# Random-feature attention, feed-forward layer, layer norms and expert-choice mixture of experts

A Trainium2 kernel in raw Bass, and a series of changes to it. Each change is traced through the code, then its result is given.

Five engine streams run side by side, those of PE, ACT, DVE and Pool made mostly of software pipelines: `layer` computes attention, the dense feed-forward part and the router per batch, and `gather`, `expert` and `scatter` carry out the expert part. SP moves inputs, logits and expert weights by DMA, PE multiplies and transposes into eight PSUM banks named `ps(0)` to `ps(7)`, and ACT and DVE evacuate them and, with Pool, normalise and split values into high and low parts. Order between engines comes only from semaphores: `after(eng, s, n)` waits until `s` has counted batch `n`, that is `n + 1`. `pipeline` unrolls the first and last iterations and puts the middle in a hardware loop, with `live` dropping batches that do not exist. Buffers made by `eb` are released by `early.close()`, and the later stages reuse their space.

## The inputs

The reference program's inputs, by name, type and shape:

~~~text
L0_attn_batch: float32 [16, 256, 128]
L0_attn_Wq: float32 [128, 128]
L0_attn_Wk: float32 [128, 128]
L0_attn_Wv: float32 [128, 128]
L0_attn_Wo: float32 [128, 128]
L0_attn_omega: float32 [128, 64]
L0_attn_W1: float32 [128, 512]
L0_attn_b1: float32 [512]
L0_attn_W2: float32 [512, 128]
L0_attn_b2: float32 [128]
L0_attn_gamma: float32 [128]
L0_attn_beta: float32 [128]
L0_ffn_router_w1: float32 [128, 128]
L0_ffn_router_w2: float32 [128, 16]
L0_ffn_w1: float32 [16, 128, 256]
L0_ffn_w2: float32 [16, 128, 256]
L0_ffn_w3: float32 [16, 256, 128]
~~~

## The kernel

This version passes the check below. Parts that the changes do not touch are left out, as marked.

~~~python
from contextlib import ExitStack
import concourse.bass as bass
from concourse import mybir
ALU = mybir.AluOpType
ACT = mybir.ActivationFunctionType
AX = mybir.AxisListType
F32 = mybir.dt.float32
F32R = mybir.dt.float32r
BF16 = mybir.dt.bfloat16
I32 = mybir.dt.int32
U32 = mybir.dt.uint32
ds = bass.ds
P = 128
INNER_EPS = 1e6
FEAT_EPS = 1e-6
LN_EPS = 1e-5
WEIGHT_EPS = 1e-9
def post_ln_block(nc, x, Wq, Wk, Wv, Wo, omega, W1, b1, W2, b2, gamma, beta,
                  router_w1, router_w2, w1, w2, w3, logits, out):
    B, S, D = x.shape
    M, DH = omega.shape
    H = D // DH
    FF = W1.shape[1]
    FC = FF // P
    E, _, EF = w1.shape
    EC = EF // P
    HID = router_w1.shape[1]
    T = S // P
    CAP = 2 * S // E
    G = B * E // P
    BG = B // G
    EQ = P // CAP
    CH = E // EQ
    SLOTS = E * CAP
    ES = B * CAP
    NF = 2 * H
    assert D == P and M == P and T == 2 and H == 2 and S == 256 and HID == P
    assert SLOTS == 512 and ES == 512 and B % 2 == 0 and E % EQ == 0 and G == 2
    SCALE = float(DH) ** -0.25
    FEAT_SCALE = float(M) ** -0.5
    with ExitStack() as ctx:
        early = ctx.enter_context(ExitStack())
        def sb(name, shape, dt=F32, stack=ctx):
            return stack.enter_context(nc.sbuf_tensor(name, shape, dt))
        def eb(name, shape, dt=F32):
            return sb(name, shape, dt, early)
        def sem(name):
            return ctx.enter_context(nc.semaphore(name))
        bank = [ctx.enter_context(nc.psum_tensor(f"bank{n}", [P, 2, 512], F32)) for n in range(4)]
        def ps(n):
            return bank[n // 2][:, n % 2, :]
# ... lines 52 to 90 left out
        wT = eb("wT", [P, 3, D])
        om_raw = eb("om_raw", [P, H, DH])
        omT = eb("omT", [P, M])
        wo = eb("wo", [P, D])
# ... lines 95 to 110 left out
        xT_l = eb("xT_l", [P, S], F32R)
        vs = [eb(f"vs{k}", [P, T, H, D + 1]) for k in range(2)]
        negmax = eb("negmax", [P, T * NF])
        feat = eb("feat", [P, T * NF, M])
# ... lines 115 to 119 left out
        y1 = eb("y1", [P, T, D])
        y = eb("y", [P, T, D])
        zhat = eb("zhat", [P, T, D])
        zT_h = eb("zT_h", [P, S], F32R)
        zT_l = eb("zT_l", [P, S], F32R)
        reluT = eb("reluT", [P, FC, S])
        resid = [eb(f"resid{k}", [P, S]) for k in range(2)]
        y2 = [eb(f"y2{k}", [P, T, D]) for k in range(2)]
        x2s = [eb(f"x2s{k}", [P, T, D]) for k in range(2)]
        rw1 = eb("rw1", [P, HID])
        rw2 = eb("rw2", [P, E])
        x2T = eb("x2T", [P, S])
        enz = eb("enz", [P, S])
        enz1 = eb("enz1", [P, S])
        sigm = eb("sigm", [P, S])
        silu = eb("silu", [P, S])
        lgs = [eb(f"lgs{k}", [E, S]) for k in range(2)]
        early.close()
        wh = [sb(f"wh{k}", [P, 2, EF], F32R) for k in range(2)]
        wl = [sb(f"wl{k}", [P, 2, EF], F32R) for k in range(2)]
        tokens = [sb(f"tokens{k}", [P, SLOTS], BF16) for k in range(2)]
        hot = [sb(f"hot{k}", [P, T, SLOTS], F32R) for k in range(2)]
        x2h = [sb(f"x2h{k}", [P, T, D], F32R) for k in range(2)]
        x2l = [sb(f"x2l{k}", [P, T, D], F32R) for k in range(2)]
        xgh = sb("xgh", [P, E, B, CAP], F32R)
# ... lines 145 to 157 left out
        s_x_all = sem("s_x_all")
        s_const = sem("s_const")
        s_sel = sem("s_sel")
        s_prep_pe = sem("s_prep_pe"); s_prep_ev = sem("s_prep_ev")
# ... lines 162 to 165 left out
        s_negmax = sem("s_negmax"); s_exp0 = sem("s_exp0"); s_exp = sem("s_exp")
        s_v = sem("s_v"); s_vs = sem("s_vs")
        s_ft0 = sem("s_ft0"); s_ft1 = sem("s_ft1"); s_feat = sem("s_feat")
        s_sc = sem("s_sc"); s_diag = sem("s_diag"); s_cross = sem("s_cross")
        s_av = sem("s_av"); s_den = sem("s_den"); s_rden = sem("s_rden"); s_y1 = sem("s_y1")
        s_y = sem("s_y"); s_st = sem("s_st"); s_mv = sem("s_mv")
        s_ve = sem("s_ve"); s_rstd = sem("s_rstd"); s_zhat = sem("s_zhat")
        s_zt = sem("s_zt"); s_zTh = sem("s_zTh"); s_zTl = sem("s_zTl")
        s_f1a = sem("s_f1a"); s_f1b = sem("s_f1b"); s_relu = sem("s_relu")
        s_f2 = sem("s_f2"); s_resid = sem("s_resid"); s_y2 = sem("s_y2")
        s_st2 = sem("s_st2"); s_mv2 = sem("s_mv2"); s_ve2 = sem("s_ve2"); s_rstd2 = sem("s_rstd2")
        s_x2 = sem("s_x2"); s_x2cp = sem("s_x2cp"); s_x2t = sem("s_x2t"); s_x2T = sem("s_x2T")
        s_hid = sem("s_hid"); s_enz = sem("s_enz"); s_enz1 = sem("s_enz1"); s_sigm = sem("s_sigm")
        s_silu = sem("s_silu"); s_lgp = sem("s_lgp"); s_lgs = sem("s_lgs")
        s_lst = [sem(f"s_lst{k}") for k in range(2)]
        s_lg = [sem(f"s_lg{g}") for g in range(G)]
        s_top = [sem(f"s_top{g}") for g in range(G)]
        s_texp = sem("s_texp"); s_lists = sem("s_lists"); s_tpe = sem("s_tpe"); s_maps = sem("s_maps")
        s_bc = sem("s_bc"); s_tokens = sem("s_tokens"); s_hot = sem("s_hot"); s_x2h = sem("s_x2h"); s_x2l = sem("s_x2l")
        s_g = sem("s_g"); s_xgh = sem("s_xgh"); s_xgl = sem("s_xgl")
        s_ew = [sem(f"s_ew{j}") for j in range(EQ)]
        s_wh = sem("s_wh"); s_wl = sem("s_wl")
        s_gv0 = sem("s_gv0"); s_gv1 = sem("s_gv1"); s_sg0 = sem("s_sg0"); s_sg1 = sem("s_sg1")
        s_h0 = sem("s_h0"); s_h1 = sem("s_h1"); s_yp = sem("s_yp"); s_ys = sem("s_ys")
        s_perm = [sem(f"s_perm{k}") for k in range(2)]
        s_cold = sem("s_cold"); s_away = sem("s_away"); s_cold2 = sem("s_cold2"); s_c = sem("s_c"); s_y3 = sem("s_y3"); s_st3 = sem("s_st3")
        s_mv3 = sem("s_mv3"); s_ve3 = sem("s_ve3"); s_rstd3 = sem("s_rstd3"); s_fin = sem("s_fin")
        s_out = [sem(f"s_out{k}") for k in range(2)]
        def after(eng, s, n):
            if isinstance(n, int) and n < 0:
                return
            eng.wait_ge(s, n + 1)
        def live(n, count):
            return not isinstance(n, int) or 0 <= n < count
        def pipeline(eng, body, count, before, behind, turn=2, lo=4):
            hi = (count - before) // turn * turn
            for i in range(-before, lo):
                body(i, i // turn, i % turn)
            with eng.Fori(lo // turn, hi // turn) as h:
                for k in range(turn):
                    body(h * turn + k, h, k)
            for i in range(hi, count + behind):
                body(i, i // turn, i % turn)
        CHOICE = (B - 2) // 2 * 2 + 1
        block = ctx.enter_context(nc.Block())
        @block.sync
        def _(sp):
            x_t = x.rearrange("b (t p) d -> b p t d", p=P)
            def fixed(n):
                return n if isinstance(n, int) else sp.snap(n)
            for h in range(H):
                sp.dma_start(om_raw[:, h, :], omega).then_inc(s_ld_feat, 16)
            sp.dma_start(w_raw[:, 0, :], Wq).then_inc(s_ld_feat, 16)
            sp.dma_start(w_raw[:, 1, :], Wk).then_inc(s_ld_feat, 16)
            sp.dma_start(wf1[:], W1).then_inc(s_ld_f1, 16)
            with nc.allow_non_contiguous_dma(reason="bias and scale vectors as columns"):
                sp.dma_start(b1c[:], b1.rearrange("(c p) -> p c", p=P)).then_inc(s_ld_f1, 16)
                sp.dma_start(gam[:], gamma.rearrange("(p a) -> p a", a=1)).then_inc(s_ld_f1, 16)
                sp.dma_start(bet[:], beta.rearrange("(p a) -> p a", a=1)).then_inc(s_ld_f1, 16)
            for t in range(T):
                sp.dma_start(x_all[:, :, t * D:(t + 1) * D],
                             x[:, t * P:(t + 1) * P, :].rearrange("b p d -> p b d")).then_inc(s_x_all, 16)
            def load_expert(e, k):
                e = ds(fixed(e), 1)
                sp.dma_start(wgv[k][:, 0, :], w1[e].rearrange("e d f -> d (e f)")).then_inc(s_ew[k], 16)
                sp.dma_start(wgv[k][:, 1, :], w2[e].rearrange("e d f -> d (e f)")).then_inc(s_ew[k], 16)
                sp.dma_start(wdn[k][:], w3[e].rearrange("e (c p) d -> p (e c) d", p=P)).then_inc(s_ew[k], 16)
            def loads(i, k):
                done = fixed(i + (-1))
                sp.wait_ge(s_xt, done)
                sp.dma_start(xs[k][:], x[ds(i, 1)].rearrange("b (t p) d -> p (b t) d", p=P)).then_inc(s_xs[k], 16)
            def stores(b, k):
                done = fixed(b + 1)
                sp.wait_ge(s_lgs, done)
                sp.dma_start(logits[ds(b, 1)].rearrange("b e s -> (b e) s"), lgs[k][:]).then_inc(s_lst[k], 16)
            def rows(g):
                for k in range(2):
                    sp.wait_ge(s_lst[k], 16 * (g + 1) * (BG // 2))
                sp.dma_start(lg[:, g, :], logits[g * BG:(g + 1) * BG].rearrange("b e s -> (b e) s")).then_inc(s_lg[g], 16)
            LAG = 7
            for i in range(2, LAG + 1):
                loads(i, i % 2)
                if i == LAG:
                    stores(0, 0)
            with sp.Fori((LAG + 1) // 2, B // 2) as h:
                for k in range(2):
                    loads(sp.snap(h * 2 + k), k)
                    stores(sp.snap(h * 2 + (k - LAG)), 1 - k)
            for j in range(EQ):
                load_expert(j, j)
            for b in range(B - LAG, B):
                stores(b, b % 2)
                if b == B - LAG:
                    rows(0)
            rows(1)
            def regroup(c, j):
                k = j % 2
                chunk, done = ds(fixed(c + 0), 1), fixed(c * EQ + (j + 1))
                sp.wait_ge(s_ys, done)
                for r in range(EQ):
                    sp.dma_start(y_all[CAP * j:CAP * (j + 1), chunk, :, r, :].rearrange("p c q d -> p (c q) d"),
                                 ys[k][CAP * r:CAP * (r + 1), :, :]).then_inc(s_perm[k], 16)
            with sp.Fori(0, CH - 1) as c:
                for j in range(EQ):
                    regroup(c, j)
                    load_expert(c * EQ + (j + EQ), j)
            for j in range(EQ):
                regroup(CH - 1, j)
            with sp.Fori(0, B // 2) as h:
                for k in range(2):
                    b, done = sp.snap(h * 2 + k), sp.snap(h * 2 + (k + 1))
                    sp.wait_ge(s_fin, done)
                    sp.dma_start(out[ds(b, 1)].rearrange("b (t p) d -> p (b t) d", p=P), outs[k][:]).then_inc(s_out[k], 16)
            for k in range(2):
                sp.wait_ge(s_out[k], 16 * (B // 2))
        @block.gpsimd
        def _(pool):
            pool.memset(ident[:], 0.0).then_inc(s_const, 1)
            pool.memset(mask[:], 1.0).then_inc(s_const, 1)
            pool.memset(minus_half[:], -0.5).then_inc(s_const, 1)
            pool.memset(inner_eps[:], INNER_EPS).then_inc(s_const, 1)
            pool.memset(ln_eps[:], LN_EPS).then_inc(s_const, 1)
            for k in range(2):
                pool.memset(vs[k][:, :, :, D:D + 1], 1.0).then_inc(s_const, 1)
            pool.iota(iota_i[:], pattern=[[1, S]], base=0, channel_multiplier=0).then_inc(s_const, 1)
            pool.iota(tok_i[:], pattern=[[P, T]], base=0, channel_multiplier=1).then_inc(s_const, 1)
            pool.wait_ge(s_const, 9)
            pool.affine_select(out=ident[:], in_=ident[:], compare_op=ALU.not_equal, fill=1.0,
                               base=0, pattern=[[-1, P]], channel_multiplier=1).then_inc(s_const, 1)
            pool.affine_select(out=mask[:], in_=mask[:], compare_op=ALU.is_ge, fill=0.0,
                               base=0, pattern=[[0, T * H], [1, P]], channel_multiplier=-1).then_inc(s_const, 1)
            def inv_std(i, s_var, s_eps, s_done, q, eps):
                after(pool, s_var, i)
                pool.tensor_tensor(ve[q][:], mv[q][:, :, 1], eps[:], ALU.add).then_inc(s_eps, 1)
                after(pool, s_eps, i)
                pool.tensor_tensor(rstd[q][:], ve[q][:], minus_half[:], ALU.pow).then_inc(s_done, 1)
            def layer(i, h, k):
                if live(i, B):
                    if isinstance(i, int) and i == 0:
# ... lines 305 to 317 left out
                if live(i - 1, B):
                    after(pool, s_x2, i - 3)
                    inv_std(i - 1, s_mv2, s_ve2, s_rstd2, 1 - k, ln_eps)
            pipeline(pool, layer, B, 2, 2)
            def gather(i, h, k):
                if live(i, B):
                    after(pool, s_x2h, i)
                    after(pool, s_g, i - 2)
                    pool.tensor_tensor(x2l[k][:].rearrange("p t d -> p (t d)").unsqueeze(1), x2_all[:, ds(i, 1), :],
                                       x2h[k][:].bitcast(F32).rearrange("p t d -> p (t d)").unsqueeze(1),
                                       ALU.subtract).then_inc(s_x2l, 1)
            pipeline(pool, gather, B, 0, 0)
            def expert(e, h, j):
                if live(e, E):
                    after(pool, s_wh, e)
                    after(pool, s_gv1, e - 2)
                    pool.tensor_tensor(wl[j % 2][:], wgv[j][:], wh[j % 2][:].bitcast(F32), ALU.subtract).then_inc(s_wl, 1)
            pipeline(pool, expert, E, 0, 0, EQ)
            def scatter(i, h, k):
                if live(i, B):
                    after(pool, s_fin, i - 2)
                    inv_std(i, s_mv3, s_ve3, s_rstd3, k, ln_eps)
            pipeline(pool, scatter, B, 0, 0)
        @block.scalar
        def _(act):
# ... lines 343 to 350 left out
            act.dma_start(rw1[:], router_w1).then_inc(s_ld_r, 16)
            act.dma_start(rw2[:], router_w2).then_inc(s_ld_r, 16)
            def high_part(j, k):
                act.activation(wh[k][:], wgv[j][:], ACT.Copy).then_inc(s_wh, 1)
            def exps(i, t):
                for f in range(NF):
                    n = t * NF + f
                    op = act.activation(feat[:, n, :], ps(t)[:, f * M:(f + 1) * M], ACT.Exp, bias=negmax[:, n:n + 1])
                op.then_inc((s_exp0, s_exp)[t], 1)
            def layer(i, h, k):
                if live(i, B):
                    after(act, s_ft0, i)
# ... lines 363 to 372 left out
                if live(i + 1, B):
                    after(act, s_v, i + 1)
                    act.activation(vs[1 - k][:, :, :, 0:D], ps(6).rearrange("p (t h d) -> p t h d", t=T, h=H),
                                   ACT.Copy).then_inc(s_vs, 1)
                    after(act, s_negmax, i + 1)
# ... lines 378 to 392 left out
                if live(i - 3, B):
                    after(act, s_hid, i - 3)
                    act.activation(enz[:], ps(6)[:, 0:S], ACT.Exp, scale=-1.0).then_inc(s_enz, 1)
                if live(i + 2, B):
                    after(act, s_xt, i + 2)
                    act.activation(xT_h[:], ps(0)[:, 0:S], ACT.Copy).then_inc(s_xTh, 1)
                if live(i - 3, B):
                    after(act, s_lgp, i - 3)
                    if not isinstance(i, int) or i >= 5:
                        act.wait_ge(s_lst[1 - k], h * 16 + (16 * k - 32))
                    act.activation(lgs[1 - k][:], ps(6)[0:E, 0:S], ACT.Copy).then_inc(s_lgs, 1)
                if isinstance(i, int) and i == CHOICE:
                    row_exps(0)
            def row_exps(g):
                act.wait_ge(s_top[g], 1)
                act.activation(lg[:, g, :], lg[:, g, :], ACT.Exp, bias=nmx[:, g:g + 1],
                               accum_out=ssum[:, g:g + 1]).then_inc(s_texp, 1)
            pipeline(act, layer, B, 2, 3, lo=6)
            row_exps(1)
            for e in range(2):
                act.wait_ge(s_ew[e], 48)
                high_part(e, e)
            def gather(i, h, k):
                if live(i, B):
                    after(act, s_g, i - 2)
                    act.activation(x2h[k][:].rearrange("p t d -> p (t d)").unsqueeze(1), x2_all[:, ds(i, 1), :],
                                   ACT.Copy).then_inc(s_x2h, 1)
                    after(act, s_bc, i)
                    after(act, s_hot, i - 2)
                    act.activation(tokens[k][:], ps(k), ACT.Copy).then_inc(s_tokens, 1)
                if live(i - 1, B):
                    after(act, s_g, i - 1)
                    act.activation(xgh[:, :, ds(i - 1, 1), :].rearrange("p e b c -> p (e b) c"),
                                   ps(3 - k).rearrange("p (e c) -> p e c", e=E), ACT.Copy).then_inc(s_xgh, 1)
            act.wait_ge(s_x2cp, B)
            pipeline(act, gather, B, 0, 1)
            def expert(e, h, j):
                k = j % 2
                if live(e, E) and not (isinstance(e, int) and e < 2):
                    act.wait_ge(s_ew[j], 48 * (h + 1) if isinstance(e, int) else h * 48 + 48)
                    after(act, s_gv1, e - 2)
                    high_part(j, k)
# ... lines 435 to 443 left out
                if live(e - 1, E):
                    after(act, s_gv1, e - 1)
                    after(act, s_h1, e - 2)
                    act.activation(sg[:, 1, :], ps(2), ACT.Silu).then_inc(s_sg1, 1)
            pipeline(act, expert, E, 0, 2, EQ)
            def scatter(i, h, k):
                if live(i, B):
                    after(act, s_c, i - 2)
                    for c in range(CH // 2):
                        op = act.activation(away[k][:, c, :], iota[:], ACT.Abs, bias=minus_tok[:, ds(i * CH + (CH // 2 + c), 1)])
                    op.then_inc(s_away, 1)
                    after(act, s_away, i)
                    for c in range(CH // 2):
                        col = ds(i * CH + (CH // 2 + c), 1)
                        op = act.activation(cold[k][:, CH // 2 + c, :], away[k][:, c, :], ACT.Relu, bias=slot_w[:, col],
                                            scale=minus_w[:, col])
                    op.then_inc(s_cold2, 1)
            pipeline(act, scatter, B, 0, 0)
        @block.vector
        def _(dve):
            dve.wait_ge(s_const, 11)
            dve.tensor_reduce(m4[:], ident[:].rearrange("p (q j) -> p j q", j=EQ), AX.X, ALU.add).then_inc(s_sel, 1)
            dve.tensor_reduce(r32[:], ident[:].rearrange("p (q j) -> p q j", j=EQ), AX.X, ALU.add).then_inc(s_sel, 1)
# ... lines 467 to 477 left out
            def split(n, h, w_part):
                return w_part[:].rearrange("p (n h m) -> p n h m", n=n, h=H)[:, :, h, :]
# ... lines 480 to 495 left out
            def ffn_weights():
                dve.wait_ge(s_ld_f1, 16 * 4)
                dve.tensor_scalar(wf1_h[:], wf1[:], gam[:], None, ALU.mult).then_inc(s_f1_ev, 1)
                dve.wait_ge(s_f1_ev, 1)
                dve.scalar_tensor_tensor(wf1_l[:], wf1[:], gam[:], wf1_h[:].bitcast(F32), ALU.mult, ALU.subtract)\
                   .then_inc(s_f1_ev, 1)
                dve.wait_ge(s_f1_pe, 1)
                dve.tensor_tensor(b1s[:], ps(7)[:, 0:FC], b1c[:], ALU.add).then_inc(s_f1_ev, 1)
            def sums(src, q, s_stats):
                for t in range(T):
                    op = dve.bn_stats(stats[q][:, t, :], src[:, t, :])
                op.then_inc(s_stats, 1)
            def moments(sums_at, q, s_done):
                for t in range(T):
                    op = dve.bn_aggr(mv[q][:, t, :], stats[sums_at][:, t, :])
                op.then_inc(s_done, 1)
            def normalise(dst, src, q, s_done):
                for t in range(T):
                    op = dve.tensor_scalar(dst[:, t, :], src[:, t, :], mv[q][:, t, 0:1], rstd[q][:, t:t + 1],
                                           ALU.subtract, ALU.mult)
                op.then_inc(s_done, 1)
            def layer(i, h, k):
                if live(i + 1, B):
                    after(dve, s_proj0, i + 1)
# ... lines 520 to 522 left out
                    dve.tensor_reduce(negmax[:, NF:], ps(1).rearrange("p (f m) -> p f m", f=NF), AX.X, ALU.max,
                                      negate=True).then_inc(s_negmax, 1)
                if live(i - 1, B):
                    after(dve, s_zTh, i - 1)
# ... lines 527 to 538 left out
                if live(i - 3, B):
                    after(dve, s_enz, i - 3)
                    dve.tensor_scalar(enz1[:], enz[:], 1.0, None, ALU.add).then_inc(s_enz1, 1)
                    after(dve, s_enz1, i - 3)
                    dve.reciprocal(sigm[:], enz1[:]).then_inc(s_sigm, 1)
                    after(dve, s_sigm, i - 3)
                    dve.tensor_tensor(silu[:], ps(6)[:, 0:S], sigm[:], ALU.mult).then_inc(s_silu, 1)
                if live(i, B):
                    after(dve, s_av, i)
# ... lines 548 to 593 left out
            def step(g, ins):
                done[g] += 1
                ins.then_inc(s_top[g], 1)
                dve.wait_ge(s_top[g], done[g])
            def row_maximum(g):
                dve.wait_ge(s_lg[g], 16)
                step(g, dve.tensor_reduce(nmx[:, g:g + 1], lg[:, g, :], AX.X, ALU.max, negate=True))
            def row_softmax(g):
                dve.wait_ge(s_texp, g + 1)
                step(g, dve.reciprocal(rsum[:, g:g + 1], ssum[:, g:g + 1]))
                step(g, dve.tensor_scalar(lg[:, g, :], lg[:, g, :], rsum[:, g:g + 1], None, ALU.mult))
            def top_tokens(g):
                for r in range(CAP // 8):
                    top = val[:, g, 8 * r:8 * r + 8]
                    step(g, dve.max(top, lg[:, g, :]))
                    step(g, dve.max_index(idx[:, g, 8 * r:8 * r + 8], top, lg[:, g, :]))
                    if r < CAP // 8 - 1:
                        step(g, dve.match_replace(lg[:, g, :], top, lg[:, g, :], -1.0))
            def gather_list(g):
                step(g, dve.tensor_copy(idxf[:, g], idx[:, g]))
                dve.tensor_tensor(r3[:, g], idxf[:, g].unsqueeze(1).to_broadcast([P, E, CAP]),
                                  m16[:].unsqueeze(2).to_broadcast([P, E, CAP]), ALU.mult).then_inc(s_lists, 1)
            def slot_lists(g):
                step(g, dve.tensor_reduce(wsum[:, g:g + 1], val[:, g], AX.X, ALU.add))
                step(g, dve.tensor_scalar(wsum[:, g:g + 1], wsum[:, g:g + 1], WEIGHT_EPS, None, ALU.add))
                step(g, dve.reciprocal(wrec[:, g:g + 1], wsum[:, g:g + 1]))
                step(g, dve.tensor_scalar(wgt[:, g], val[:, g], wrec[:, g:g + 1], None, ALU.mult))
                dve.tensor_tensor(idx4[:, g], idxf[:, g].unsqueeze(1).to_broadcast([P, EQ, CAP]),
                                  m4[:].unsqueeze(2).to_broadcast([P, EQ, CAP]), ALU.mult)
                dve.tensor_tensor(wgt4[:, g], wgt[:, g].unsqueeze(1).to_broadcast([P, EQ, CAP]),
                                  m4[:].unsqueeze(2).to_broadcast([P, EQ, CAP]), ALU.mult).then_inc(s_tpe, 1)
            choice = [row_maximum, row_softmax, top_tokens, gather_list, slot_lists]
            pipeline(dve, layer, B, 2, 3)
            for part in choice[4:]:
                part(0)
            for part in choice:
                part(1)
            def gather(i, h, k):
                if live(i, B):
                    after(dve, s_tokens, i)
                    after(dve, s_g, i - 2)
                    for t in range(T):
                        op = dve.tensor_scalar(hot[k][:, t, :], tokens[k][:], tok[:, t:t + 1], None, ALU.is_equal)
                    op.then_inc(s_hot, 1)
                if live(i - 1, B):
                    after(dve, s_xgh, i - 1)
                    row = ds(i - 1, 1)
                    dve.tensor_tensor(xgl[:, :, row, :].rearrange("p e b c -> p (e b) c"),
                                      ps(3 - k).rearrange("p (e c) -> p e c", e=E),
                                      xgh[:, :, row, :].rearrange("p e b c -> p (e b) c").bitcast(F32),
                                      ALU.subtract).then_inc(s_xgl, 1)
            pipeline(dve, gather, B, 0, 1)
            dve.wait_ge(s_tpe, G + 1)
            half = B * CH
# ... lines 648 to 651 left out
            def expert(e, h, j):
                k = j % 2
                if live(e, E):
                    after(dve, s_yp, e - 2)
                    after(dve, s_sg0, e)
                    dve.tensor_tensor(hm[k][:, 0, :], sg[:, 0, :], ps(1), ALU.mult).then_inc(s_h0, 1)
                    after(dve, s_sg1, e)
                    dve.tensor_tensor(hm[k][:, 1, :], sg[:, 1, :], ps(3), ALU.mult).then_inc(s_h1, 1)
            pipeline(dve, expert, E, 0, 0, EQ)
            def cold_maps(i, k):
                after(dve, s_c, i - 2)
                for c in range(CH // 2):
                    col = ds(i * CH + c, 1)
                    op = dve.tensor_scalar(cold[k][:, c, :], iota[:], slot_tok[:, col], slot_w[:, col],
                                           ALU.is_equal, ALU.mult)
                op.then_inc(s_cold, 1)
            def scatter(i, h, k):
# ... lines 669 to 678 left out
                if live(i - 1, B):
                    after(dve, s_rstd3, i - 1)
                    if not isinstance(i, int) or i >= 3:
                        dve.wait_ge(s_out[1 - k], (h * 16 if k else h * 16 - 16))
                    normalise(outs[1 - k], y3[1 - k], 1 - k, s_fin)
                if live(i, B):
                    moments(k, k, s_mv3)
            pipeline(dve, scatter, B, 1, 1)
        @block.tensor
        def _(pe):
            pe.wait_ge(s_const, 11)
            pe.wait_ge(s_ld_feat, 16 * (2 + H))
            for n in range(2):
# ... lines 692 to 696 left out
            for n in range(2):
                for h in range(H):
                    head = slice(h * DH, (h + 1) * DH)
                    op = pe.matmul(ps(1 + h)[:, n * M:(n + 1) * M], wT[head, n, :], omT[head, :], start=True, stop=True)
            op.then_inc(s_prep_pe, 1)
            pe.wait_ge(s_vo_ev, 1)
            for h in range(H):
                head = slice(h * DH, (h + 1) * DH)
                op = pe.matmul(ps(4 + h)[:, 0:D], wT[head, 2, :], wo[head, :], start=True, stop=True)
            op.then_inc(s_vo_pe, 1)
            def transposes(dst, src, s):
                for t in range(T):
                    op = pe.transpose(dst[:, t * P:(t + 1) * P], src[:, t, :], ident[:])
                op.then_inc(s, 1)
            def features(i):
                after(pe, s_exp, i)
                for f in range(NF):
                    for t in range(T):
                        op = pe.transpose(ps(2 + f // 2)[:, f % 2 * S + t * P:f % 2 * S + (t + 1) * P],
                                          feat[:, t * NF + f, :], ident[:])
                    if f % 2:
                        op.then_inc((s_ft0, s_ft1)[f // 2], 1)
            def project(i):
                if not live(i - 1, B) and i == 0:
                    pe.wait_ge(s_prep_ev, 2 + 2 * H)
                    pe.wait_ge(s_vo_ev, 1 + 2 * H)
                after(pe, s_xTl, i)
                after(pe, s_exp, i - 1)
                after(pe, s_lgs, i - 5)
                for t in range(T):
                    tile = slice(t * P, (t + 1) * P)
                    for n, (part, wf, wvo) in enumerate(((xT_l, wfeat_h, wvo_h), (xT_h, wfeat_h, wvo_h), (xT_h, wfeat_l, wvo_l))):
                        flags = dict(start=(n == 0), stop=(n == 2))
                        op = pe.matmul(ps(t), part[:, tile], wf[:], **flags)
                        if n == 2:
                            op.then_inc((s_proj0, s_proj1)[t], 1)
                        op = pe.matmul(ps(6)[:, t * H * D:(t + 1) * H * D], part[:, tile], wvo[:], **flags)
                op.then_inc(s_v, 1)
            def qk(i):
                after(pe, s_feat, i)
                after(pe, s_x2T, i - 3)
                after(pe, s_y, i - 1)
                for h in range(H):
                    q, kf = featT[:, h, :], featT[:, H + h, :]
                    for t in range(T):
                        tile = slice(t * P, (t + 1) * P)
                        pe.matmul(ps(4)[:, (h * T + t) * P:(h * T + t + 1) * P], kf[:, tile], q[:, tile], start=True, stop=True)
                    op = pe.matmul(ps(5)[:, h * P:(h + 1) * P], kf[:, 0:P], q[:, P:S], start=True, stop=True)
                op.then_inc(s_sc, 1)
            def attend(i, k):
                after(pe, s_diag, i)
                after(pe, s_cross, i)
                after(pe, s_vs, i)
                w = D + 1
                for h in range(H):
                    pe.matmul(ps(4)[:, h * w:(h + 1) * w], diag[:, h * T, :], vs[k][:, 0, h, :], start=True, stop=True)
                for h in range(H):
                    to = ps(5)[:, h * w:(h + 1) * w]
                    pe.matmul(to, cross[:, h, :], vs[k][:, 0, h, :], start=True, stop=False)
                    op = pe.matmul(to, diag[:, h * T + 1, :], vs[k][:, 1, h, :], start=False, stop=True)
                op.then_inc(s_av, 1)
            def ffn_up(i):
                if isinstance(i, int) and i == 0:
                    pe.wait_ge(s_f1_ev, 3)
                after(pe, s_zTl, i)
                for c in range(FC):
                    to, cols = ps(2 + c // 2)[:, c % 2 * S:(c % 2 + 1) * S], slice(c * P, (c + 1) * P)
                    pe.matmul(to, wf1_h[:, cols], zT_l[:], start=True, stop=False)
                    pe.matmul(to, wf1_h[:, cols], zT_h[:], start=False, stop=False)
                    op = pe.matmul(to, wf1_l[:, cols], zT_h[:], start=False, stop=True)
                    if c % 2:
                        op.then_inc((s_f1a, s_f1b)[c // 2], 1)
            def ffn_down(i, t):
                for c in range(FC):
                    op = pe.matmul(ps(7)[:, t * D:(t + 1) * D], reluT[:, c, t * P:(t + 1) * P], wf2[:, c, :],
                                   start=(c == 0), stop=(c == FC - 1))
                if t == T - 1:
                    op.then_inc(s_f2, 1)
            def layer(i, h, k):
                if live(i, B):
                    features(i)
                if live(i - 3, B):
                    after(pe, s_x2, i - 3)
                    after(pe, s_y, i - 1) if live(i - 1, B) else None
                    transposes(ps(5), x2s[1 - k], s_x2t)
                if live(i + 1, B):
# ... lines 783 to 786 left out
                    transposes(ps(7), zhat, s_zt)
                if live(i, B):
                    qk(i)
                if live(i - 1, B):
                    ffn_up(i - 1)
                if live(i - 3, B):
                    if isinstance(i, int) and i == 3:
                        pe.wait_ge(s_ld_r, 16 * 2)
                    after(pe, s_x2T, i - 3)
                    if live(i + 1, B):
                        after(pe, s_vs, i + 1)
                    else:
                        after(pe, s_lgs, i - 4)
                    pe.matmul(ps(6)[:, 0:S], rw1[:], x2T[:], start=True, stop=True).then_inc(s_hid, 1)
                if live(i, B):
                    attend(i, k)
                if live(i - 1, B):
                    if isinstance(i, int) and i == 1:
                        pe.wait_ge(s_ld_f2, 16 * (1 + T))
                    after(pe, s_relu, i - 1)
                    ffn_down(i - 1, 0)
                    ffn_down(i - 1, 1)
                if live(i - 3, B):
                    after(pe, s_silu, i - 3)
                    pe.matmul(ps(6)[0:E, 0:S], rw2[:], silu[:], start=True, stop=True).then_inc(s_lgp, 1)
                if live(i + 2, B):
                    if isinstance(i, int):
                        pe.wait_ge(s_xs[k], 16 * (h + 2))
                    else:
                        pe.wait_ge(s_xs[k], h * 16 + 32)
                    if live(i + 1, B):
                        after(pe, s_exp0, i + 1)
                    transposes(ps(0), xs[k], s_xt)
                if isinstance(i, int) and i == -1:
                    pe.wait_ge(s_ld_f1, 16 * 4)
                    for c in range(FC):
                        op = pe.matmul(ps(7)[:, c:c + 1], wf1[:, c * P:(c + 1) * P], bet[:], start=True, stop=True)
                    op.then_inc(s_f1_pe, 1)
            pipeline(pe, layer, B, 2, 3)
            pe.wait_ge(s_lists, G)
            def gather(i, h, k):
                if live(i + 1, B):
                    n = i + 1
                    after(pe, s_tokens, i - 1)
                    g = n // BG
                    pe.matmul(ps(1 - k), lb[:, ds(n, 1), :].rearrange("p a m -> p (a m)"),
                              r3[:, ds(g, 1)].rearrange("p a e c -> p (a e c)"), start=True, stop=True).then_inc(s_bc, 1)
                if live(i, B):
                    after(pe, s_hot, i)
                    after(pe, s_x2l, i)
                    after(pe, s_xgl, i - 2)
                    for t in range(T):
                        for part in (x2l, x2h):
                            op = pe.matmul(ps(2 + k), part[k][:, t, :], hot[k][:, t, :],
                                           start=(t == 0 and part is x2l), stop=(t == T - 1 and part is x2h))
                    op.then_inc(s_g, 1)
            pipeline(pe, gather, B, 1, 0)
            pe.wait_ge(s_tpe, G)
            for g in range(G):
                cols = slice(g * P // EQ, (g + 1) * P // EQ)
                pe.matmul(ps(6)[:, cols], idx4[:, g].rearrange("p j c -> p (j c)"), r32[:], start=True, stop=True)
                op = pe.matmul(ps(7)[:, cols], wgt4[:, g].rearrange("p j c -> p (j c)"), r32[:], start=True, stop=True)
            op.then_inc(s_tpe, 1)
            def expert(e, h, j):
                k = j % 2
                def gate_value(c, s):
                    xh, xl = (x[:, ds(e, 1)].rearrange("p a b c -> p (a b c)") for x in (xgh, xgl))
                    for n in range(2):
                        wide = slice(c * P, (c + 1) * P)
                        to = ps(2 * c + n)
                        pe.matmul(to, wl[k][:, n, wide], xh, start=True, stop=False)
                        pe.matmul(to, wh[k][:, n, wide], xl, start=False, stop=False)
                        op = pe.matmul(to, wh[k][:, n, wide], xh, start=False, stop=True)
                    op.then_inc(s, 1)
                if live(e, E):
# ... lines 862 to 876 left out
            def scatter(i, h, k):
                if live(i, B):
                    after(pe, s_cold, i)
                    after(pe, s_cold2, i)
                    after(pe, s_y3, i - 2)
                    for t in range(T):
                        for c in range(CH):
                            src = y_flat[:, c, ds(i, 1), :].rearrange("p a d -> p (a d)")
                            op = pe.matmul(ps(k)[:, t * D:(t + 1) * D], cold[k][:, c, t * P:(t + 1) * P], src,
                                           start=(c == 0), stop=(c == CH - 1))
                    op.then_inc(s_c, 1)
# ... lines 888 to 891 left out
_INS = ['L0_attn_batch', 'L0_attn_Wq', 'L0_attn_Wk', 'L0_attn_Wv', 'L0_attn_Wo', 'L0_attn_omega', 'L0_attn_W1',
        'L0_attn_b1', 'L0_attn_W2', 'L0_attn_b2', 'L0_attn_gamma', 'L0_attn_beta', 'L0_ffn_router_w1',
        'L0_ffn_router_w2', 'L0_ffn_w1', 'L0_ffn_w2', 'L0_ffn_w3']
def kernel(**inputs):
# ... lines 896 to 901 left out
    for name in _INS:
        a = _np.ascontiguousarray(inputs[name])
        arrays[f"in_{name}_dram"] = a
        args.append(nc.dram_tensor(f"in_{name}_dram", a.shape, _mybir.dt.from_np(a.dtype), kind="ExternalInput").ap())
    shape = inputs['L0_attn_batch'].shape
    experts = inputs['L0_ffn_w1'].shape[0]
    logits = nc.dram_tensor("router_logits", (shape[0], experts, shape[1]), _mybir.dt.float32, kind="Internal").ap()
    res = nc.dram_tensor("out_0_dram", shape, _mybir.dt.float32, kind="ExternalOutput").ap()
# ... lines 910 to 913 left out
~~~

## The check

Each version is built for the chip and then run in the instruction-level simulator with its race detector on. The run must end, and the outputs must be finite and agree with the reference within bounds. A version can fail by a data race (a PSUM bank conflict among them), a semaphore race, a deadlock, NaN or inf, wrong values, a read of memory that it has not written, or a refusal by the build. The simulator fills memory that was never written with NaN and refuses most reads of bytes that still belong to an earlier tile.

## Change 1, to the kernel above

~~~diff
--- before.py
+++ after.py
@@ -796,19 +796,25 @@
                     if live(i + 1, B):
                         after(pe, s_vs, i + 1)
                     else:
-                        after(pe, s_lgs, i - 4)
+                        after(pe, s_lgs, i - 5)
                     pe.matmul(ps(6)[:, 0:S], rw1[:], x2T[:], start=True, stop=True).then_inc(s_hid, 1)
+                if live(i - 1, B):
+                    ffn_up(i - 1)
                 if live(i, B):
                     attend(i, k)
+                if live(i - 4, B):
+                    after(pe, s_silu, i - 4)
+                    if live(i - 3, B):
+                        after(pe, s_enz, i - 3)
+                    else:
+                        after(pe, s_lgs, i - 5)
+                    pe.matmul(ps(6)[0:E, 0:S], rw2[:], silu[:], start=True, stop=True).then_inc(s_lgp, 1)
                 if live(i - 1, B):
                     if isinstance(i, int) and i == 1:
                         pe.wait_ge(s_ld_f2, 16 * (1 + T))
                     after(pe, s_relu, i - 1)
                     ffn_down(i - 1, 0)
                     ffn_down(i - 1, 1)
-                if live(i - 3, B):
-                    after(pe, s_silu, i - 3)
-                    pe.matmul(ps(6)[0:E, 0:S], rw2[:], silu[:], start=True, stop=True).then_inc(s_lgp, 1)
                 if live(i + 2, B):
                     if isinstance(i, int):
                         pe.wait_ge(s_xs[k], 16 * (h + 2))
@@ -822,7 +828,7 @@
                     for c in range(FC):
                         op = pe.matmul(ps(7)[:, c:c + 1], wf1[:, c * P:(c + 1) * P], bet[:], start=True, stop=True)
                     op.then_inc(s_f1_pe, 1)
-            pipeline(pe, layer, B, 2, 3)
+            pipeline(pe, layer, B, 2, 4, lo=6)
             pe.wait_ge(s_lists, G)
             def gather(i, h, k):
                 if live(i + 1, B):
~~~

The change delays the `rw2` matmul by one layer with new waits, runs PE's layer pipeline one iteration longer, relaxes a tail `s_lgs` wait and adds an `ffn_up(i - 1)` call before `attend`. Two things are to be checked: whether the waits on `s_enz`, `s_silu` and `s_lgp` let that matmul be reached and follow every read of `ps(6)`, and whether `s_f1a` and `s_f1b` rise once per batch.

In its layer 4 PE issues the `rw2` matmul of batch 0 behind `after(pe, s_enz, i - 3)`, which asks for `s_enz` at 2. ACT raises that count in its own layer 4. Before it, ACT's layer 3 stops at `after(act, s_lgp, i - 3)` for `s_lgp` at 1, and that increment belongs to the held matmul. PE and ACT would wait for each other. DVE's `silu` read of `ps(6)` for batch `i - 3` is not awaited either.

`ffn_up(i - 1)` still stands after `qk(i)`, so the added call is a second one, and `s_f1a` and `s_f1b` rise twice per batch. In the kernel given, `ffn_up(1)` follows `after(pe, s_relu, i - 1)` for batch 0, so whoever fills `reluT` from `ps(2)` is released at `s_f1a` = 1.

In PE's layer 1 the `i - 3` block is not live and the two calls adjoin. The second passes `after(pe, s_zTl, i)` at once and writes `ps(2)` again, while `s_relu` is awaited only before `ffn_down`. That read and PE's write of bank 2 are unordered, three layers before the circle could close.

Verdict: it fails with a data race.

Result: the version failed with a data race.

~~~text
PsumBankConflict: PSUM bank conflict (core 0): Activation READ(bank1) and the earlier PE WRITE(bank1) both use PSUM bank 2, partitions 0-31, and nothing orders them: the earlier instruction is PE instruction #110 and engine Activation is only synchronized with PE instructions through #98. Two engines may not access one 2048-byte PSUM bank within the same 32-partition quadrant at the same time, reads included and whether or not their bytes overlap (here partitions 0-127 on PE and 0-127 on Activation): the bank is one single-ported RAM per partition and the hardware does not arbitrate. On trn2 the NEFF runs to completion and NRT reports TRAINIUM_NC_ERROR_TYPE_PSUM_COLLISION (NRT_EXEC_COMPLETED_WITH_ERR, code 1004), a colliding read can return corrupted data and a colliding Activation or DVE write is mostly dropped; measured for every pairing of a PE write, an Activation read or write and a DVE read or write in one block, clean across quadrants and across banks. Order the two with a semaphore wait, or put them on different banks. (neuron-cc's scheduler fences such pairs, in a pass concourse does not run; Tile serializes the accesses to each PSUM bank.)
[cut]
~~~

## Change 2, to the kernel above

~~~diff
--- before.py
+++ after.py
@@ -197,7 +197,8 @@
             eng.wait_ge(s, n + 1)
         def live(n, count):
             return not isinstance(n, int) or 0 <= n < count
-        def pipeline(eng, body, count, before, behind, turn=2, lo=4):
+        def pipeline(eng, body, count, before, behind, turn=2):
+            lo = 4
             hi = (count - before) // turn * turn
             for i in range(-before, lo):
                 body(i, i // turn, i % turn)
@@ -286,7 +287,7 @@
             pool.memset(inner_eps[:], INNER_EPS).then_inc(s_const, 1)
             pool.memset(ln_eps[:], LN_EPS).then_inc(s_const, 1)
             for k in range(2):
-                pool.memset(vs[k][:, :, :, D:D + 1], 1.0).then_inc(s_const, 1)
+                pool.memset(vs[k][:, :, :, DH:DH + 1], 1.0).then_inc(s_const, 1)
             pool.iota(iota_i[:], pattern=[[1, S]], base=0, channel_multiplier=0).then_inc(s_const, 1)
             pool.iota(tok_i[:], pattern=[[P, T]], base=0, channel_multiplier=1).then_inc(s_const, 1)
             pool.wait_ge(s_const, 9)
@@ -407,7 +408,7 @@
                 act.wait_ge(s_top[g], 1)
                 act.activation(lg[:, g, :], lg[:, g, :], ACT.Exp, bias=nmx[:, g:g + 1],
                                accum_out=ssum[:, g:g + 1]).then_inc(s_texp, 1)
-            pipeline(act, layer, B, 2, 3, lo=6)
+            pipeline(act, layer, B, 2, 3)
             row_exps(1)
             for e in range(2):
                 act.wait_ge(s_ew[e], 48)
~~~

The change fixes `lo` at 4 inside `pipeline`, so that ACT's `layer` enters its loop two iterations sooner, and moves the memset of ones in `vs` to column `DH`. Two things are to be checked: whether ACT's looped `s_lst` wait asks for the right count at iterations 4 and 5, and whether every column of `vs` that `attend` reads holds its intended value.

ACT's loop now starts at `h` = 2, so iterations 4 and 5 use the wait `h * 16 + (16 * k - 32)`. At 4, `k` = 0 and the wait asks `s_lst[1]` for 0; batch 1 is the first to use `lgs[1]`, so nothing need be awaited. At 5, `k` = 1 and it asks `s_lst[0]` for 16, the finished store of batch 0, before batch 2 enters `lgs[0]`. Both counts are right.

`vs[k]` has `D + 1` = 129 columns per head, and `DH` is 64, so the memset now fills column 64. ACT's copy to `vs[1 - k][:, :, :, 0:D]` writes columns 0 to 127. It comes later, because it waits for `s_v`, and PE starts only after `pe.wait_ge(s_const, 11)`, which covers the memsets. Column 64 therefore ends as an ordinary projected value.

Neither write reaches column 128. `attend(0, 0)` waits for `s_vs` and then streams `vs[k][:, 0, h, :]`, all `w = D + 1` columns. Its first matmul takes column 128 of `vs[0]` from memory that was never written, where the ones should be.

Verdict: it reads memory that it has not written, or goes out of bounds.

Result: the version read memory that it had not written, or went out of bounds.

~~~text
RuntimeError: Attempt to read data for sbuf tensor vs0 (id: 80) accessed memory that's partially uninitialized
~~~

## Change 3, to the kernel above

~~~diff
--- before.py
+++ after.py
@@ -175,7 +175,7 @@
         s_f2 = sem("s_f2"); s_resid = sem("s_resid"); s_y2 = sem("s_y2")
         s_st2 = sem("s_st2"); s_mv2 = sem("s_mv2"); s_ve2 = sem("s_ve2"); s_rstd2 = sem("s_rstd2")
         s_x2 = sem("s_x2"); s_x2cp = sem("s_x2cp"); s_x2t = sem("s_x2t"); s_x2T = sem("s_x2T")
-        s_hid = sem("s_hid"); s_enz = sem("s_enz"); s_enz1 = sem("s_enz1"); s_sigm = sem("s_sigm")
+        s_hid = sem("s_hid"); s_z = sem("s_z"); s_enz = sem("s_enz"); s_enz1 = sem("s_enz1"); s_sigm = sem("s_sigm")
         s_silu = sem("s_silu"); s_lgp = sem("s_lgp"); s_lgs = sem("s_lgs")
         s_lst = [sem(f"s_lst{k}") for k in range(2)]
         s_lg = [sem(f"s_lg{g}") for g in range(G)]
@@ -242,21 +242,18 @@
                 for k in range(2):
                     sp.wait_ge(s_lst[k], 16 * (g + 1) * (BG // 2))
                 sp.dma_start(lg[:, g, :], logits[g * BG:(g + 1) * BG].rearrange("b e s -> (b e) s")).then_inc(s_lg[g], 16)
-            LAG = 7
-            for i in range(2, LAG + 1):
+            LAG = 8
+            for i in range(2, LAG):
                 loads(i, i % 2)
-                if i == LAG:
-                    stores(0, 0)
-            with sp.Fori((LAG + 1) // 2, B // 2) as h:
+            with sp.Fori(LAG // 2, B // 2) as h:
                 for k in range(2):
                     loads(sp.snap(h * 2 + k), k)
-                    stores(sp.snap(h * 2 + (k - LAG)), 1 - k)
+                    stores(sp.snap(h * 2 + (k - LAG)), k)
             for j in range(EQ):
                 load_expert(j, j)
+            rows(0)
             for b in range(B - LAG, B):
                 stores(b, b % 2)
-                if b == B - LAG:
-                    rows(0)
             rows(1)
             def regroup(c, j):
                 k = j % 2
~~~

The change declares a semaphore `s_z`, raises `LAG` to 8 so that each logits store follows a later load, and issues `rows(0)` before the trailing stores. Two things are to be checked: whether every store that `rows(0)` awaits through `s_lst` is issued before it, and whether `stores(b)` behind `loads(b + 8)` is reached without needing ACT to pass its own `s_lst` wait.

The asserts make `E * CAP` and `B * CAP` both 512 and `G` 2, so `B` = `E` = 16 and `BG` = 8. `sp.Fori(LAG // 2, B // 2)` runs `h` from 4 to 7 and issues the stores of batches 0 to 7. Four go to each `s_lst[k]`, making 64 counts. `rows(0)` waits for 16 * 1 * 4 = 64 on each, so every store it needs stands before it. The trailing loop adds four stores each, and `rows(1)` asks for 128.

From layer 5 on, ACT's copy to `lgs` waits for store `i - 5`; at 5 the formula gives 16. That store stands behind `loads(i + 3)`, which needs `s_xt` at `i + 2`. ACT has already passed `after(act, s_xt, i + 2)`, meaning `i + 3`. The `loads(i + 2)` behind that count follows no store later than `i - 7`, which ACT copied in layer `i - 4`. The store's own `s_lgs` count, `i - 4`, came from ACT's layer `i - 2`.

From store 8 on no `loads` call intervenes, only the `load_expert` calls, which wait for nothing, and `rows(0)`. The last store that `rows(0)` awaits needs `s_lgs` at 8, reached in layer 10, and ACT first needs store 8 in layer 13. No circle closes, and each buffer is stored before it is refilled.

Verdict: it passes the check.

Result: the version passed the check.
